# A change to a kernel

A Trainium2 kernel in raw Bass. Each change is traced through the code before it is run; then its result is given, and at the end why.

## The inputs

From the reference program:

~~~python
kernel_name = 'mk_xattn_seq_d4_seqx_r8_53e653'
~~~

The reference program's inputs, by name, type and shape:

~~~text
x: float32 [32, 64, 256]
ctx_2048: float32 [32, 64, 256]
mask_Bx1xSxS2_ff0: float32 [32, 1, 64, 64]
mask_BxS2_ik0: int32 [32, 64]
L0_xattn_Wn: float32 [64, 64]
L0_xattn_bn: float32 [64]
L0_xattn_Wm: float32 [64, 64]
L0_xattn_bm: float32 [64]
L0_xattn_Wl: float32 [64, 64]
L0_xattn_bl: float32 [64]
L0_xattn_Wo: float32 [64, 64]
L0_xattn_bo: float32 [64]
L1_xattn_ln1_scale: float32 [256]
L1_xattn_ln1_offset: float32 [256]
L1_xattn_wq1: float32 [256, 2048]
L1_xattn_bq1: float32 [2048]
L1_xattn_wk1: float32 [256, 2048]
L1_xattn_bk1: float32 [2048]
L1_xattn_wv1: float32 [256, 2048]
L1_xattn_bv1: float32 [2048]
L1_xattn_wo1: float32 [2048, 256]
L1_xattn_bo1: float32 [256]
L1_xattn_bias_k1: float32 [1, 1, 16, 128]
L1_xattn_bias_v1: float32 [1, 1, 16, 128]
L1_xattn_ln2_scale: float32 [256]
L1_xattn_ln2_offset: float32 [256]
L1_xattn_wq2: float32 [256, 2048]
L1_xattn_bq2: float32 [2048]
L1_xattn_wk2: float32 [256, 2048]
L1_xattn_bk2: float32 [2048]
L1_xattn_wv2: float32 [256, 2048]
L1_xattn_bv2: float32 [2048]
L1_xattn_wo2: float32 [2048, 256]
L1_xattn_bo2: float32 [256]
L1_xattn_bias_k2: float32 [1, 1, 16, 128]
L1_xattn_bias_v2: float32 [1, 1, 16, 128]
L1_xattn_ln_mlp_scale: float32 [256]
L1_xattn_ln_mlp_offset: float32 [256]
L1_xattn_w_fc1: float32 [256, 1024]
L1_xattn_b_fc1: float32 [1024]
L1_xattn_w_fc2: float32 [1024, 256]
L1_xattn_b_fc2: float32 [256]
L2_xattn_Wq: float32 [256, 256]
L2_xattn_bq: float32 [256]
L2_xattn_Wk: float32 [256, 64]
L2_xattn_bk: float32 [64]
L2_xattn_Wv: float32 [256, 64]
L2_xattn_bv: float32 [64]
L2_xattn_Wo: float32 [256, 256]
L2_xattn_bo: float32 [256]
L2_xattn_gamma: float32 [256]
L2_xattn_beta: float32 [256]
L3_xattn_q_w: float32 [256, 256]
L3_xattn_q_b: float32 [256]
L3_xattn_kv_w: float32 [256, 512]
L3_xattn_kv_b: float32 [512]
L3_xattn_out_w: float32 [256, 256]
L3_xattn_out_b: float32 [256]
L3_xattn_postnorm_w: float32 [256]
L3_xattn_mlp_w1: float32 [256, 1024]
L3_xattn_mlp_b1: float32 [1024]
L3_xattn_mlp_w2: float32 [1024, 256]
L3_xattn_mlp_b2: float32 [256]
~~~

## The kernel

This version passes the check below. Parts that the changes do not touch are left out, as marked.

~~~python
import concourse.bass as bass
from concourse import mybir
from contextlib import ExitStack
import numpy as np
F32 = mybir.dt.float32
F32R = mybir.dt.float32r
I32 = mybir.dt.int32
ALU = mybir.AluOpType
ACT = mybir.ActivationFunctionType
X_AXIS = mybir.AxisListType.X
B, T, D = 32, 64, 256
P = 128
PAIRS = B * T // P
KT = D // P
TOK = B * T
BLK = 512
NBLK = TOK // BLK
PPB = BLK // P
H1, K1 = 16, 128
HG = 4
# ... lines 21 to 23 left out
BANK, PSUM_BANKS = 512, 8
ds = bass.ds
class Mem:
    def __init__(self, nc, tag, psum=None):
        self.nc, self.tag, self.psum, self.stack, self.banks, self.sems = nc, tag, psum, ExitStack(), 0, []
# ... lines 29 to 38 left out
    def sb(self, name, shape, dt=F32):
        return self.stack.enter_context(self.nc.sbuf_tensor(f"{self.tag}_{name}", shape, dt))
    def ps(self, name, shape=(P, 512)):
        size, at = int(np.prod(shape[1:])), self.banks * BANK
        self.banks += -(-size // BANK)
        assert self.banks <= PSUM_BANKS, name
        view = self.psum[0:shape[0], at:at + size]
        dims = " ".join(f"d{n}" for n in range(len(shape) - 1))
        sizes = {f"d{n}": s for n, s in enumerate(shape[1:])}
        return view.rearrange(f"p ({dims}) -> p {dims}", **sizes) if len(shape) > 2 else view
    def sem(self, name):
        self.sems.append(self.stack.enter_context(self.nc.semaphore(f"{self.tag}_{name}")))
        return self.sems[-1]
# ... lines 52 to 58 left out
def load(nc, sp, loads, arrived):
    if not loads:
        return
    with nc.allow_non_contiguous_dma(reason="biases of interleaved keys and values: 512 words"):
        for dst, src in loads:
            sp.dma_start(dst, src).then_inc(arrived, 16)
    sp.wait_ge(arrived, 16 * len(loads))
# ... lines 66 to 73 left out
        rows = m.sb("rows", [5 * H1, 2, P])
# ... lines 75 to 77 left out
        cols_ps = m.ps("cols_ps", (P, 2, 5 * H1))
# ... lines 79 to 86 left out
        rows_in, cols_psum = m.sem("rows_in"), m.sem("cols_psum")
# ... lines 88 to 111 left out
            def _(pool):
                pool.memset(G.ident[:, :], 0.0).then_inc(ident_zero, 1)
                pool.wait_ge(ident_zero, 1)
                pool.affine_select(out=G.ident[:, :], in_=G.ident[:, :], compare_op=ALU.not_equal, fill=1.0,
                                   base=0, pattern=[[-1, P]], channel_multiplier=1).then_inc(ident_made, 1)
                pool.memset(G.minus_half[:, :], -0.5).then_inc(half_made, 1)
                pool.wait_ge(half_made, 1)
                for t in range(2):
                    for half in range(2):
                        ps = slice(half * PAIRS // 2, (half + 1) * PAIRS // 2)
                        pool.wait_ge(mv_done[t], ps.stop)
                        pool.tensor_scalar(rstd[t][:, ps], mv[t][:, ps, 1], 1e-5, None, ALU.add).then_inc(eps_added[t], 1)
                        pool.wait_ge(eps_added[t], half + 1)
                        pool.tensor_tensor(rstd[t][:, ps], rstd[t][:, ps], G.minus_half[:, 0:PAIRS // 2], ALU.pow).then_inc(rstd_done[t], 1)
# ... lines 126 to 147 left out
            def _(act):
                for p in range(PAIRS):
                    act.wait_ge(transposed, p + 1)
                    act.activation(G.ctx_hi[:, :, p * P:(p + 1) * P], ctx_psum[p % 3][:, :, :], ACT.Copy).then_inc(hi_done, 1)
                act.wait_ge(shift_done, 1)
                for p in range(PAIRS):
                    act.activation(G.xn[:, PAIRS + p, :], G.ctx_tok[:, p, :], ACT.Identity,
                                   bias=shift[:, p:p + 1], scale=rstd[0][:, p:p + 1])
# ... lines 156 to 203 left out
        s_ps = [m.ps(f"s_ps{i}", (P, 2, D)) for i in range(2)]
        t_ps = [m.ps(f"t_ps{i}", (P, 2, D)) for i in range(2)]
        o_ps = m.ps("o_ps", (P, D))
        c_fixed, mix_psum, mix_done, s_psum = (m.sem(n) for n in ("c_fixed", "mix_psum", "mix_done", "s_psum"))
        max_done, exp_done, rsum_done, prob_done = (m.sem(n) for n in ("max_done", "exp_done", "rsum_done", "prob_done"))
        t_psum, t_act, t_dve = (m.sem(n) for n in ("t_psum", "t_act", "t_dve"))
        y_psum, y_done, o_psum, x_done = (m.sem(n) for n in ("y_psum", "y_done", "o_psum", "x_done"))
# ... lines 211 to 213 left out
            def _(pool):
                def body(j, front, back):
                    for q in range(2):
                        if front:
                            u = 2 * j + q
                            if back:
                                pool.wait_ge(y_psum, u - 1)
                            pool.tensor_copy(c_fix[q][:, :], G.ctx_tok[:, ds(u, 1), :]).then_inc(c_fixed, 1)
                body(0, True, False)
                with pool.Fori(1, STEPS) as j:
                    body(j, True, True)
# ... lines 225 to 335 left out
def phase_features(nc, G, tag, src, dst_hi, dst_lo, kind, eps=0.0, scale=None, offset=None,
                   update=False, mlp=None, loads=(), have_stats=True,
                   attention=None):
# ... lines 339 to 355 left out
        arrived = m.sem("arrived")
        if attention:
            i_att, wo_dram, bo_dram = attention
            wo, bo = m.sb("wo", [P, H1, D]), m.sb("bo", [1, D])
# ... lines 360 to 494 left out
                def normalize(b):
                    dve.wait_ge(rstd_done, b + 1)
                    dve.wait_ge(mv_done, PPB * (b + 1))
                    for p in range(PPB * b, PPB * (b + 1)):
                        if kind == "ln":
                            dve.tensor_scalar(normed[:, p, :], src[:, p, :], mv[:, p, 0:1], rstd[:, p:p + 1],
                                              ALU.subtract, ALU.mult).then_inc(normed_done, 1)
                        else:
                            dve.tensor_scalar(normed[:, p, :], src[:, p, :], rstd[:, p:p + 1], None,
                                              ALU.mult).then_inc(normed_done, 1)
# ... lines 505 to 530 left out
class Operands:
    pass
# ... lines 533 to 539 left out
    w.loads = [(w.stage_qk[:, h, n, :, :], w.qk_dram[n][:, :, h * K1:(h + 1) * K1]) for h in range(2) for n in range(2)] + \
              [(w.stage_vo[:, :].rearrange("p (k n) -> p k n", k=KT), w.v_dram[:, :, 0:HG * K1])]
    return w
def phase_layer1_attention(nc, A, G, i, w):
    NI = NG * NBLK
    KP = T + 1
    CHUNKS = HG * PPB
    GROUPS = ((0, 6), (6, 12), (12, 16))
# ... lines 548 to 551 left out
        k_sb = m.sb("k_sb", [P, HG, 2 * PPB, KP])
        v_sb = m.sb("v_sb", [P, PPB, HG * K1])
        pt = m.sb("pt", [P, HG, 2, 2, 2, T])
# ... lines 555 to 560 left out
        rmax, rsum, rinv = (m.sb(n, [P, CHUNKS]) for n in ("rmax", "rsum", "rinv"))
        bp_t = m.sb("bp_t", [P, 2, 2, 2, T])
        q_ps, k_ps = m.ps("q_ps"), m.ps("k_ps")
        s_ps = [m.ps(f"s_ps{n}", (P, b - a, KP)) for n, (a, b) in enumerate(GROUPS)]
        t_ps = [m.ps(f"t_ps{n}", (P, 2, 2, P)) for n in range(2)]
        o_full = m.ps("o_ps")
        v_ps = [q_ps, k_ps]
        flat = [t[:, :, :, :].rearrange("p h a n -> p (h a n)") for t in t_ps]
        c_ps = [q_ps, k_ps, flat[0], flat[1]]
        o_ps = [o_full[:, 0:D], flat[1][:, 0:D]]
# ... lines 571 to 575 left out
        q_psum, k_psum, v_psum, s_psum, t_psum, c_psum, o_psum, bt_psum = (m.sem(n) for n in
            ("q_psum", "k_psum", "v_psum", "s_psum", "t_psum", "c_psum", "o_psum", "bt_psum"))
# ... lines 578 to 580 left out
        max_done, shifted, exp_done, sum_done, inv_done, prob_ready = (m.sem(n) for n in
            ("max_done", "shifted", "exp_done", "sum_done", "inv_done", "prob_ready"))
# ... lines 583 to 587 left out
            def _(sp):
                for g in range(NG):
                    for h in range(2 if g == 0 else 0, HG):
                        sp.wait_ge(wqk_ready, HG * g + h - 1)
                        for n in range(2):
                            head = HG * g + h
                            sp.dma_start(stage_qk[:, h % 2, n, :, :],
                                         w.qk_dram[n][:, :, head * K1:(head + 1) * K1]).then_inc(qk_in[h % 2], 16)
                    if g:
                        sp.wait_ge(wo_ready, g)
                        sp.dma_start(stage_vo[:, :].rearrange("p (k n) -> p k n", k=KT),
                                     w.v_dram[:, :, HG * K1 * g:HG * K1 * (g + 1)]).then_inc(vo_in, 16)
                    sp.wait_ge(wv_ready, g + 1)
                    sp.dma_start(stage_vo[:, :].rearrange("p (h n) -> p h n", h=HG),
                                 w.o_dram[:, HG * g:HG * (g + 1), :]).then_inc(vo_in, 16)
# ... lines 603 to 705 left out
                def context(j):
                    for copied in v_ready:
                        pe.wait_ge(copied, 2 * j + 2)
                    pe.wait_ge(q_ready, HG * min(j + 2, NI))
                    pe.wait_ge(k_ready, HG * min(j + 2, NI))
                    for h in range(HG):
                        pe.wait_ge(pt_ready, 4 * j + 2 * (h // 2) + 2 if h < 2 else 4 * j + 4)
                        for p in range(PPB):
                            mm = pe.matmul(c_ps[h][:, p * P:(p + 1) * P], v_sb[:, p, h * K1:(h + 1) * K1],
                                           pt[:, h, p // 2, p % 2, :, :].rearrange("p u t -> p (u t)"), start=True, stop=True)
                        mm.then_inc(c_psum, 1)
# ... lines 717 to 756 left out
                def exponent(j, group):
                    a, b = GROUPS[group]
                    act.wait_ge(shifted, len(GROUPS) * j + group + 1)
                    act.activation(soft[:, a:b, :], soft[:, a:b, :], ACT.Exp, scale=q_scale).then_inc(exp_done, 1)
# ... lines 761 to 817 left out
                def normalize(j, group):
                    a, b = GROUPS[group]
                    done = len(GROUPS) * j + group + 1
                    dve.wait_ge(exp_done, done)
                    dve.tensor_reduce(rsum[:, a:b], soft[:, a:b, :], X_AXIS, ALU.add).then_inc(sum_done, 1)
                    dve.wait_ge(sum_done, done)
                    dve.reciprocal(rinv[:, a:b], rsum[:, a:b]).then_inc(inv_done, 1)
                    dve.wait_ge(inv_done, done)
                    if j:
                        dve.wait_ge(t_psum, 2 * j)
                    dve.tensor_tensor(prob[:, a:b, :], soft[:, a:b, 0:T],
                                      rinv[:, a:b].unsqueeze(2).to_broadcast([P, b - a, T]), ALU.mult).then_inc(prob_ready, 1)
# ... lines 830 to 840 left out
                def add_output(j, p):
                    pair = PPB * (j % NBLK) + p
                    dve.wait_ge(o_psum, PPB * j + p + 1)
                    dve.tensor_tensor(G.x_res[:, pair, :], o_ps[p % 2], G.x_res[:, pair, :], ALU.add).then_inc(x_added, 1)
                    if last_group(j):
                        dve.wait_ge(x_added, PPB * j + p + 1)
                        dve.bn_stats(G.stats[:, pair, :], G.x_res[:, pair, :])
# ... lines 848 to 873 left out
    w.w_loads = [(w.w1[:, :, :], w1_dram.rearrange("(k p) n -> p k n", p=P)),
                 (w.w2[:, :, :], w2_dram.rearrange("(f p) n -> p f n", p=P))]
    w.small_loads = [(w.b1_rows[:, :], b1_dram.rearrange("(f p) -> f p", p=P)),
                     (w.b2[:, :], b2_dram.rearrange("(o n) -> o n", o=1).partition_broadcast(P))]
# ... lines 878 to 885 left out
def phase_mlp(nc, G, tag, feat_hi, feat_lo, w, func, join_context=False, loads=()):
# ... lines 887 to 895 left out
        arrived, b1_psum, b1_done, b2_added = (m.sem(n) for n in ("arrived", "b1_psum", "b1_done", "b2_added"))
        hid_psum, raw_done, hi_done, act_ready, out_psum, x_done = (m.sem(n) for n in
            ("hid_psum", "raw_done", "hi_done", "act_ready", "out_psum", "x_done"))
        with nc.Block() as block:
            @block.sync
            def _(sp):
                load(nc, sp, loads, arrived)
            @block.gpsimd
            def _(pool):
                for p in range(PAIRS):
                    pool.tensor_tensor(G.x_res[:, p, :], G.x_res[:, p, :], w.b2[:, :], ALU.add).then_inc(b2_added, 1)
                if join_context:
                    for k in range(KT):
                        for q in range(NBLK):
                            whole, hi, lo = (t[:, k, q * BLK:(q + 1) * BLK] for t in (G.ctx_f, G.ctx_hi, G.ctx_lo))
                            pool.tensor_tensor(whole, hi.bitcast(F32), lo.bitcast(F32), ALU.add)
# ... lines 912 to 949 left out
            def _(act):
                act.wait_ge(b1_psum, 1)
                act.activation(b1[:, :], hid_ps[0][:, 0:FT], ACT.Copy).then_inc(b1_done, 1)
                act.wait_ge(b1_done, 1)
                def block_of_tokens(j, first):
                    for f in range(FT):
                        n = FT * j + f
                        act.wait_ge(hid_psum, n + 1)
                        if not first or f >= 2:
                            act.wait_ge(act_ready, n - 1)
                        act.activation(act_raw[f % 2][:, :], hid_ps[f % RING][:, :], func, bias=b1[:, f:f + 1]).then_inc(raw_done, 1)
                block_of_tokens(0, True)
                with act.Fori(1, NBLK) as j:
                    block_of_tokens(j, False)
# ... lines 964 to 986 left out
MAKE_V, SCORE, EXP, NORMALIZE, TURN, VALUES, OUTPUT, ADD = 3, 2, 3, 4, 5, 6, 7, 7
# ... lines 988 to 993 left out
def narrow_operands(m, A, layer):
    two = layer == 2
    w = Operands()
    w.wq = m.sb(f"wq{layer}", [P, KT, D])
    w.wkv = m.sb(f"wkv{layer}", [P, KT, 2, 64] if two else [P, KT, 2 * D])
    w.wo = m.sb(f"wo{layer}", [P, KT, D])
    w.rows = m.sb(f"rows{layer}", [4 if two else 6, P])
    w.o_bias = m.sb(f"o_bias{layer}", [P, D])
    if not two:
        w.mask = m.sb(f"mask{layer}", [P, B * T], I32)
# ... lines 1004 to 1006 left out
        w.loads = [(w.rows[c:c + 1, 64 * g:64 * g + 64].rearrange("o (v d) -> o v d", d=8), q_bias[c:c + 1, g]) for c in range(2) for g in range(2)] + \
# ... lines 1008 to 1013 left out
        bias = name("bo")
    else:
        name = lambda n: A[f"L3_xattn_{n}"]
        kv_bias = name("kv_b").rearrange("(c p w) -> w c p", c=2, w=2)
        w.loads = [(w.rows[0:2, :], name("q_b").rearrange("(c p) -> c p", p=P)),
                   (w.rows[2:4, :], kv_bias[0]), (w.rows[4:6, :], kv_bias[1]),
                   (w.wq[:, :, :], name("q_w").rearrange("(k p) n -> p k n", p=P)),
                   (w.wkv[:, :, :], name("kv_w").rearrange("(k p) n -> p k n", p=P)),
                   (w.wo[:, :, :], name("out_w").rearrange("(k p) n -> p k n", p=P)),
                   (w.mask[:, :], A["mask_BxS2_ik0"].rearrange("(o b) t -> o (b t)", o=1).partition_broadcast(P))]
        bias = name("out_b")
    w.loads.append((w.o_bias[:, :], bias.rearrange("(o n) -> o n", o=1).partition_broadcast(P)))
    return w
def phase_narrow_attention(nc, A, G, layer, w, dst, loads=()):
    two = layer == 2
    GR, NK = (8, 64) if two else (4, 128)
    HD = 8 if two else 16
# ... lines 1031 to 1034 left out
    with Mem(nc, f"l{layer}", G.psum) as m:
        kv_cols = 64 if two else D
        BV = 3 if two else 4
        KC = P if two else D
        wq = m.sb("wq", [P, KT, D]) if two else w.wq
        wk = m.sb("wk", [P, KT, KC])
        wv = m.sb("wv", [P, KT, kv_cols])
        wo = w.wo
        cols = m.sb("cols", [P, 8])
        mask = m.sb("mask", [P, B, NK])
        spread = m.sb("spread", [P, 8])
        odd_even = m.sb("odd_even", [P, 2])
        q_bd = [m.sb(f"q_bd{n}", [P, 2, 2, P] if two else [P, 2, 2, 8 * T]) for n in range(2)]
# ... lines 1048 to 1052 left out
        pt = [m.sb(f"pt{n}", [P, 4, P]) for n in range(2)]
        ot = m.sb("ot", [P, 2, P])
        even_part = m.sb("even_part", [P, T])
        rmax, rsum, rinv = ([m.sb(f"{n}{r}", [P, GR]) for r in range(2)] for n in ("rmax", "rsum", "rinv"))
        s_ps = [m.ps(f"s_ps{n}") for n in range(2)]
        t_ps, c_ps, o_ps = m.ps("t_ps"), m.ps("c_ps", (P, P)), m.ps("o_ps", (P, D))
        q_ps = m.ps("q_ps", (P, 2, P))
        k_ps = m.ps("k_ps", (P, P) if two else (P, 2, 2, P))
        v_ps = m.ps("v_ps", (P, 1 if two else 2, kv_cols))
        mask_in, arrived, spread_made, q_zero, v_zero, bias_added = (m.sem(n) for n in
            ("mask_in", "arrived", "spread_made", "q_zero", "v_zero", "bias_added"))
        w_ready, cols_psum, cols_done, mask_done = (m.sem(n) for n in
            ("w_ready", "cols_psum", "cols_done", "mask_done"))
        vx_ready, q_psum, k_psum, v_psum, q_done, k_done, v_done = (m.sem(n) for n in
            ("vx_ready", "q_psum", "k_psum", "v_psum", "q_done", "k_done", "v_done"))
        s_psum, masked, max_done, shifted, exp_done, sum_done, inv_done, prob_ready = (m.sem(n) for n in
            ("s_psum", "masked", "max_done", "shifted", "exp_done", "sum_done", "inv_done", "prob_ready"))
        t_psum, pt_done, c_psum, even_done, ot_done, o_psum, x_done = (m.sem(n) for n in
# ... lines 1071 to 1074 left out
        with nc.Block() as block:
            @block.sync
            def _(sp):
                if two:
                    for g in range(2):
                        sp.dma_start(mask[64 * g:64 * g + 64, :, :],
                                     A["mask_Bx1xSxS2_ff0"].rearrange("b o q t -> q (b o) t")).then_inc(mask_in, 16)
                load(nc, sp, loads, arrived)
            @block.gpsimd
            def _(pool):
                pool.memset(spread[:, :], 1.0).then_inc(spread_made, 1)
                n = 1
                for base in (0, 64) if two else (0,):
                    for cm, b0, pat in ((1, -base, -HD), (-1, base + HD - 1, HD)):
                        pool.wait_ge(spread_made, n)
                        rows_ = slice(base, base + (64 if two else P))
                        pool.affine_select(out=spread[rows_, :], in_=spread[rows_, :], compare_op=ALU.is_ge, fill=0.0,
                                           base=b0 + cm * base, pattern=[[pat, 8]], channel_multiplier=cm).then_inc(spread_made, 1)
# ... lines 1093 to 1096 left out
                def body(j, front, back):
                    for i, at in unit_slots(j, front, back):
# ... lines 1099 to 1109 left out
                        if i == 1 and at(0):
                            pair = at(0)[0]
# ... lines 1112 to 1115 left out
            def _(pe):
# ... lines 1117 to 1120 left out
                def accumulate(out, products):
                    for n, (a, b) in enumerate(products):
                        mm = pe.matmul(out, a, b, start=(n == 0), stop=(n == len(products) - 1))
                    return mm
                def body(j, front, back):
                    for i, at in unit_slots(j, front, back):
# ... lines 1127 to 1134 left out
                        if at(SCORE):
                            pair, t, par = at(SCORE)
# ... lines 1137 to 1148 left out
                        if i == 0 and at(0):
                            pair = at(0)[0]
                            x_new, ctx = (t[:, :, ds(pair * P, P)] for t in (G.feat_f, G.ctx_f))
# ... lines 1152 to 1164 left out
                        if i == MAKE_V and at(MAKE_V):
                            pair = at(MAKE_V)[0]
# ... lines 1167 to 1171 left out
                            mm.then_inc(v_psum, 1)
                        if at(OUTPUT) and at(OUTPUT)[1] == UNITS - 1:
                            pair = at(OUTPUT)[0]
                            pe.wait_ge(ot_done, UNITS * (pair + 1))
                            pe.wait_ge(x_done, pair + 1)
                            accumulate(o_ps[:, :], [(ot[:, c, :], wo[:, c, :]) for c in range(KT)]).then_inc(o_psum, 1)
                        if at(VALUES):
                            pair, t, par = at(VALUES)
                            n, b, c = UNITS * pair + t, t // 2, t % 2
                            pe.wait_ge(pt_done, n + 1)
                            pe.wait_ge(v_done, pair + 1)
                            wait(pe, ot_done, n)
                            v = v_bd[par][:, b, :] if two else v_bd[par][:, b, c, :]
                            accumulate(c_ps[0:VR, :], [(v[:, VR * q:VR * (q + 1)], pt[t % 2][:, q, :]) for q in range(4)]).then_inc(c_psum, 1)
                skewed(pe, STEPS, body)
            @block.scalar
            def _(act):
                act.wait_ge(cols_psum, 1)
                n_rows = w.rows.shape[0]
                act.activation(cols[:, 0:n_rows], c_ps[:, 0:n_rows], ACT.Copy).then_inc(cols_done, 1)
                act.wait_ge(cols_done, 1)
# ... lines 1193 to 1196 left out
                def body(j, front, back):
                    for i, at in unit_slots(j, front, back):
                        if at(EXP):
                            act.wait_ge(shifted, number(at(EXP)) + 1)
                            tile = soft[at(EXP)[1]]
                            act.activation(tile[:, :, :], tile[:, :, :], ACT.Exp).then_inc(exp_done, 1)
                        if at(TURN):
                            act.wait_ge(t_psum, number(at(TURN)) + 1)
                            act.activation(pt[at(TURN)[1] % 2][:, :, :].rearrange("p q n -> p (q n)"), t_ps[:, :], ACT.Copy).then_inc(pt_done, 1)
                        prep, half = (at(0)[0], at(0)[2]) if at(0) else (None, None)
                        if prep is not None and i == 0 and two:
                            act.wait_ge(q_psum, prep + 1)
                            for c in range(2):
# ... lines 1210 to 1212 left out
                                a.then_inc(q_done, 1)
                        if prep is not None and i == 0 and not two:
                            act.wait_ge(k_psum, prep + 1)
# ... lines 1216 to 1218 left out
                            a.then_inc(k_done, 1)
                        if prep is not None and i == MAKE_V:
                            act.wait_ge(v_psum, prep + 1)
# ... lines 1222 to 1231 left out
                            a.then_inc(v_done, 1)
                        if at(VALUES):
                            n, b, c = number(at(VALUES)), at(VALUES)[1] // 2, at(VALUES)[1] % 2
                            act.wait_ge(c_psum, n + 1)
                            if two:
# ... lines 1237 to 1239 left out
                                a.then_inc(ot_done, 1)
                            else:
                                act.activation(even_part[:, :], c_ps[:, 0:T], ACT.Identity, bias=cols[:, BV + c:BV + c + 1],
                                               scale=odd_even[:, 0:1]).then_inc(even_done, 1)
                skewed(act, STEPS, body)
            @block.vector
            def _(dve):
                if two:
                    for n in range(2):
                        dve.memset(q_bd[n][:, :, :, :], 0.0).then_inc(q_zero, 1)
                for k in range(KT):
                    if two:
                        keys = w.wkv[:, k, 0, :].unsqueeze(1).to_broadcast([P, 2, 64])
# ... lines 1253 to 1256 left out
                    else:
                        kv = w.wkv[:, k, :].rearrange("p (c w) -> p w c", w=2)
                        values = kv[:, 1, :]
                        dve.tensor_copy(wk[:, k, :], kv[:, 0, :])
                    copied = dve.tensor_copy(wv[:, k, :], values)
                copied.then_inc(w_ready, 1)
                dve.memset(rmax[0][:, :], 0.0).then_inc(x_done, 1)
                dve.wait_ge(x_done, 1)
                if not two:
                    dve.wait_ge(spread_made, 3)
                    dve.tensor_reduce(odd_even[:, :], spread[:, :].rearrange("p (h e) -> p e h", e=2), X_AXIS, ALU.add).then_inc(mask_done, 1)
# ... lines 1268 to 1270 left out
                else:
                    dve.tensor_scalar(mask[:, :, 0:T], w.mask[:, :].rearrange("p (b t) -> p b t", b=B), 0, dropped,
                                      ALU.is_equal, ALU.mult).then_inc(mask_done, 1)
                    dve.wait_ge(mask_done, 2)
                dve.wait_ge(spread_made, 5 if two else 3)
                dve.wait_ge(cols_done, 1)
                def make_vx(prep):
                    wait(dve, v_psum, prep)
                    for k in range(KT):
                        for s, src in enumerate((G.ctx_f,) if two else (G.ctx_f, G.feat_f)):
                            tokens = src[:, k, ds(prep * P, P)]
# ... lines 1282 to 1286 left out
                def add_output(pair):
                    dve.wait_ge(o_psum, pair + 1)
                    dve.wait_ge(bias_added, pair + 1)
                    x = dst[:, ds(pair, 1), :]
                    dve.tensor_tensor(x, o_ps[:, :], x, ALU.add).then_inc(x_done, 1)
                def body(j, front, back):
                    for i, at in unit_slots(j, front, back):
                        prep, half = (at(0)[0], at(0)[2]) if at(0) else (None, None)
                        if at(NORMALIZE):
                            n, t = number(at(NORMALIZE)), at(NORMALIZE)[1]
                            dve.wait_ge(exp_done, n + 1)
                            dve.tensor_reduce(rsum[t % 2][:, :], soft[t][:, :, :], X_AXIS, ALU.add).then_inc(sum_done, 1)
                            dve.wait_ge(sum_done, n + 1)
                            wait(dve, prob_ready, n - 1)
                            dve.reciprocal(rinv[t % 2][:, :], rsum[t % 2][:, :]).then_inc(inv_done, 1)
                        if prep is not None and i == 2:
                            make_vx(prep)
                        if at(SCORE):
                            pair, t, _ = at(SCORE)
                            n, b = UNITS * pair + t, t // 2
                            s3 = s_ps[t % 2][:, :].rearrange("p (g t) -> p g t", g=GR)
                            dve.wait_ge(s_psum, n + 1)
                            wait(dve, prob_ready, n - 3)
                            dve.scalar_tensor_tensor(soft[t][:, :, :], s3, score_scale,
                                                     mask[:, ds(2 * pair + b, 1), :].to_broadcast([P, GR, NK]),
                                                     ALU.mult, ALU.add).then_inc(masked, 1)
                            dve.wait_ge(masked, n + 1)
                            wait(dve, shifted, n - 1)
                            dve.tensor_reduce(rmax[t % 2][:, :], soft[t][:, :, :], X_AXIS, ALU.max).then_inc(max_done, 1)
                        if prep is not None and i == 0 and two:
                            dve.wait_ge(k_psum, prep + 1)
                            dve.scalar_tensor_tensor(k_bd[half][:, :, :], k_ps[:, :].unsqueeze(1).to_broadcast([P, 8, P]),
                                                     cols[:, 2:3], spread[:, :].unsqueeze(2).to_broadcast([P, 8, P]),
                                                     ALU.add, ALU.mult).then_inc(k_done, 1)
                        if prep is not None and i < 2 and not two:
                            c = i
                            dve.wait_ge(q_psum, prep + 1)
                            for b in range(2):
                                q = dve.scalar_tensor_tensor(
                                    q_bd[half][:, c, b, :].rearrange("p (h t) -> p h t", h=8),
                                    q_ps[:, c, b * T:(b + 1) * T].unsqueeze(1).to_broadcast([P, 8, T]),
                                    cols[:, c:c + 1], spread[:, :].unsqueeze(2).to_broadcast([P, 8, T]),
                                    ALU.add, ALU.mult)
                            q.then_inc(q_done, 1)
                        if at(ADD) and at(ADD)[1] == UNITS - 1:
                            add_output(at(ADD)[0])
                        if at(VALUES) and not two:
                            n, b, c = number(at(VALUES)), at(VALUES)[1] // 2, at(VALUES)[1] % 2
                            dve.wait_ge(even_done, n + 1)
# ... lines 1336 to 1341 stand in the diff
    G = Global()
    with Mem(nc, "g") as m:
        G.psum = m.stack.enter_context(nc.psum_tensor("psum", [P, PSUM_BANKS * BANK], F32))
        G.x_res = m.sb("x_res", [P, PAIRS, D])
        G.ident = m.sb("ident", [P, P])
        G.minus_half = m.sb("minus_half", [P, 2 * PAIRS])
        G.stats = m.sb("stats", [P, PAIRS, 6])
        G.ctx_f = m.sb("ctx_f", [P, KT, TOK])
        layer2 = narrow_operands(m, A, 2)
        with Mem(nc, "split") as ms:
            G.ctx_hi = ms.sb("ctx_hi", [P, KT, TOK], F32R)
            G.ctx_lo = ms.sb("ctx_lo", [P, KT, TOK], F32R)
            G.cols = ms.sb("cols", [P, 2, 5 * H1])
            G.bvo = ms.sb("bvo", [P, D])
            with Mem(nc, "c") as mc:
                G.ctx_tok = mc.sb("ctx_tok", [P, PAIRS, D])
                G.w_t = mc.sb("w_t", [P, 4, P])
                G.bias0 = mc.sb("bias0", [P, 4])
                G.obias = mc.sb("obias", [P, 1])
                G.xn = mc.sb("xn", [P, 2 * PAIRS, D])
                phase_setup(nc, A, G)
                phase_layer0(nc, A, G)
            G.bias_prob = ms.sb("bias_prob", [P, PAIRS, H1 + 1])
            feat = [ms.sb(n, [P, KT, TOK], F32R) for n in ("feat_hi", "feat_lo")]
            G.feat_hi, G.feat_lo = feat
            for i in (1, 2):
                with Mem(nc, f"w{i}") as mw:
                    w = attention_operands(mw, A, i)
                    phase_features(nc, G, f"ln{i}", G.x_res, *feat, "ln", 1e-5,
                                   A[f"L1_xattn_ln{i}_scale"], A[f"L1_xattn_ln{i}_offset"], loads=w.loads,
                                   attention=(i, A[f"L1_xattn_wo{i}"], A[f"L1_xattn_bo{i}"]))
                    phase_layer1_attention(nc, A, G, i, w)
            with Mem(nc, "m1") as mm:
                mlp = mlp_operands(mm, *(A[f"L1_xattn_{n}"] for n in ("w_fc1", "b_fc1", "w_fc2", "b_fc2")))
                mlp = mlp_split(mm, mlp, loaded=False)
                phase_features(nc, G, "ln3", G.x_res, *feat, "ln", 1e-5,
                               A["L1_xattn_ln_mlp_scale"], A["L1_xattn_ln_mlp_offset"], mlp=mlp)
                phase_mlp(nc, G, "mlp1", *feat, mlp, ACT.Gelu, join_context=True, loads=layer2.loads)
        attn_out = m.sb("attn_out", [P, PAIRS, D])
# ... lines 1381 to 1392 stand in the diff
            phase_features(nc, G, "rms", attn_out, *feat, "rms", 1e-6, A["L3_xattn_postnorm_w"], mlp=mlp, have_stats=False)
            phase_mlp(nc, G, "mlp3", *feat, mlp, ACT.Gelu_apprx_tanh)
        phase_store(nc, G.x_res, out)
def phase_store(nc, src, out):
    with Mem(nc, "st") as m:
        stored = m.sem("stored")
        with nc.Block() as block:
            @block.sync
            def _(sp):
                sp.dma_start(out.rearrange("(p b) t d -> (b t) p d", b=2), src[:, :, :]).then_inc(stored, 16)
                sp.wait_ge(stored, 16)
def kernel(**inputs):
    import numpy as _np
    import concourse.bacc as _bacc
    from concourse import mybir as _mybir
    from concourse.bass_utils import run_bass_kernel_spmd as _run
    nc = _bacc.Bacc("TRN2", target_bir_lowering=False, num_devices=1)
    arrays, args = {}, {}
    for name, value in inputs.items():
        a = _np.ascontiguousarray(value)
        arrays[f"in_{name}"] = a
        args[name] = nc.dram_tensor(f"in_{name}", a.shape, _mybir.dt.from_np(a.dtype), kind="ExternalInput").ap()
    out = nc.dram_tensor("out_0", (B, T, D), F32, kind="ExternalOutput").ap()
    build(nc, args, out)
    r = _run(nc, [arrays], core_ids=[0])
    return r.results[0]["out_0"]
~~~

## The check

Each version is built for the chip and then run in the instruction-level simulator with its race detector on. The run must end, and the outputs must be finite and agree with the reference within bounds. A version can fail by a data race, a semaphore race, a deadlock, NaN or inf, wrong values, a read of memory that it has not written, or a refusal by the build. The simulator fills memory that was never written with NaN and refuses most reads of bytes that still belong to an earlier tile.

## Change 1, to the kernel above

~~~diff
--- before.py
+++ after.py
@@ -1336,6 +1336,312 @@
                             dve.scalar_tensor_tensor(ot[:, c, b * T:(b + 1) * T], c_ps[:, T:2 * T], odd_even[:, 1:2],
                                                      even_part[:, :], ALU.mult, ALU.add).then_inc(ot_done, 1)
                 skewed(dve, STEPS, body)
+def latent_operands(m, A):
+    name = lambda n: A[f"L3_xattn_{n}"]
+    w = Operands()
+    w.wq, w.wkv, w.wo = m.sb("wq3", [P, KT, D]), m.sb("wkv3", [P, KT, 2 * D]), m.sb("wo3", [P, KT, D])
+    w.rows, w.o_bias = m.sb("rows3", [6, P]), m.sb("o_bias3", [P, D])
+    w.mask, w.mask_t = m.sb("mask3", [P, TOK], I32), m.sb("mask_t3", [T, B], I32)
+    kv_bias = name("kv_b").rearrange("(c p w) -> w c p", c=2, w=2)
+    mask = A["mask_BxS2_ik0"]
+    w.loads = [(w.rows[0:2, :], name("q_b").rearrange("(c p) -> c p", p=P)),
+               (w.rows[2:4, :], kv_bias[0]), (w.rows[4:6, :], kv_bias[1]),
+               (w.wq[:, :, :], name("q_w").rearrange("(k p) n -> p k n", p=P)),
+               (w.wkv[:, :, :], name("kv_w").rearrange("(k p) n -> p k n", p=P)),
+               (w.wo[:, :, :], name("out_w").rearrange("(k p) n -> p k n", p=P)),
+               (w.mask[:, :], mask.rearrange("(o b) t -> o (b t)", o=1).partition_broadcast(P)),
+               (w.mask_t[:, :], mask.rearrange("b t -> t b")),
+               (w.o_bias[:, :], name("out_b").rearrange("(o n) -> o n", o=1).partition_broadcast(P))]
+    return w
+def phase_latent_attention(nc, A, G, w, dst, loads=()):
+    NH, HD = 16, 16
+    TILES, ROWS = 4, 32
+    with Mem(nc, "l3", G.psum) as m:
+        wk, wv = m.sb("wk", [P, KT, D]), m.sb("wv", [P, KT, D])
+        cols, bv_wide = m.sb("cols", [P, 6]), m.sb("bv_wide", [P, KT, P])
+        masked, keep = m.sb("masked", [P, TOK]), m.sb("keep", [P, B])
+        spread, own, diag = m.sb("spread", [P, 8]), m.sb("own", [P, 2]), m.sb("diag", [P, 4])
+        pick = m.sb("pick", [P, P], F32R)
+        gap = m.sb("gap", [P, KT, P])
+        q_bd, k_sb = m.sb("q_bd", [P, 2, 2, 2, P]), m.sb("k_sb", [P, 2, 2, 2, P])
+        v_one = m.sb("v_one", [P, 2, 2, NH, HD + 1])
+        rmax, lift = m.sb("rmax", [P, TILES, ROWS]), m.sb("lift", [P, 4, P], F32R)
+        pt = m.sb("pt", [P, TILES, 2, 2, 2, T])
+        rinv, ctx_n, ot = m.sb("rinv", [P, NH]), m.sb("ctx_n", [P, NH, HD]), m.sb("ot", [P, 2, P])
+        s_ps = m.ps("s_ps", (P, TILES, 2, 2, P))
+        k_ps, v_ps, c_bank, q_bank = m.ps("k_ps", (P, 2, 2, P)), m.ps("v_ps", (P, 2, D)), m.ps("c_bank"), m.ps("q_bank")
+        c_ps = c_bank[:, 0:NH * (HD + 1)].rearrange("p (h d) -> p h d", h=NH)
+        ct_ps = c_bank[:, 0:D].rearrange("p (c n) -> p c n", c=2)
+        q_ps = q_bank[:, 0:D].rearrange("p (c n) -> p c n", c=2)
+        mt_ps, cols_ps, bias_ps = q_bank[:, D:D + P], q_bank[:, 0:6], c_bank[:, 0:D]
+        o_ps = k_ps[:, 0, :, :].rearrange("p s n -> p (s n)")
+        arrived, spread_made, own_made, diag_made, pick_made, rmax_zero = (m.sem(n) for n in
+            ("arrived", "spread_made", "own_made", "diag_made", "pick_made", "rmax_zero"))
+        w_ready, cols_psum, cols_done, bv_done, bias_psum, bias_done, masked_done, keep_done = (m.sem(n) for n in
+            ("w_ready", "cols_psum", "cols_done", "bv_done", "bias_psum", "bias_done", "masked_done", "keep_done"))
+        gap_step, chosen, ones_done, bias_added = (m.sem(n) for n in ("gap_step", "chosen", "ones_done", "bias_added"))
+        q_psum, k_psum, v_psum, q_done, k_done, v_done = (m.sem(n) for n in
+            ("q_psum", "k_psum", "v_psum", "q_done", "k_done", "v_done"))
+        a_psum, max_done, mt_psum, lift_done, b_psum, exp_done = (m.sem(n) for n in
+            ("a_psum", "max_done", "mt_psum", "lift_done", "b_psum", "exp_done"))
+        c_psum, inv_done, norm_done, ct_psum, ot_done, o_psum, x_done = (m.sem(n) for n in
+            ("c_psum", "inv_done", "norm_done", "ct_psum", "ot_done", "o_psum", "x_done"))
+        def there(pair):
+            return 0 <= pair < PAIRS
+        def batch(b):
+            return slice(T * b, T * b + T)
+        with nc.Block() as block:
+            @block.sync
+            def _(sp):
+                load(nc, sp, loads, arrived)
+            @block.gpsimd
+            def _(pool):
+                pool.memset(spread[:, :], 1.0).then_inc(spread_made, 1)
+                for n, (cm, b0, pat) in enumerate(((1, 0, -HD), (-1, HD - 1, HD))):
+                    pool.wait_ge(spread_made, n + 1)
+                    pool.affine_select(out=spread[:, :], in_=spread[:, :], compare_op=ALU.is_ge, fill=0.0,
+                                       base=b0, pattern=[[pat, 8]], channel_multiplier=cm).then_inc(spread_made, 1)
+                def choose(p):
+                    cols_ = slice(p * P, (p + 1) * P)
+                    ctx, x_new = G.ctx_f[:, :, cols_], G.feat_f[:, :, cols_]
+                    pool.tensor_tensor(gap[:, :, :], x_new, ctx, ALU.subtract).then_inc(gap_step, 1)
+                    pool.wait_ge(gap_step, 2 * p + 1)
+                    pool.tensor_tensor(gap[:, :, :], gap[:, :, :], masked[:, cols_].unsqueeze(1).to_broadcast([P, KT, P]),
+                                       ALU.mult).then_inc(gap_step, 1)
+                    pool.wait_ge(gap_step, 2 * p + 2)
+                    pool.tensor_tensor(ctx, ctx, gap[:, :, :], ALU.add).then_inc(chosen, 1)
+                    pool.wait_ge(chosen, p + 1)
+                def weigh(p):
+                    if p >= 2:
+                        pool.wait_ge(c_psum, p - 1)
+                    pool.tensor_copy(v_one[:, p % 2, :, :, HD:HD + 1], keep[:, 2 * p:2 * p + 2].unsqueeze(2).unsqueeze(3)
+                                     .to_broadcast([P, 2, NH, 1])).then_inc(ones_done, 1)
+                def residual(p):
+                    pool.tensor_tensor(dst[:, p, :], G.x_res[:, p, :], w.o_bias[:, :], ALU.add).then_inc(bias_added, 1)
+                pool.wait_ge(masked_done, 1)
+                choose(0)
+                choose(1)
+                pool.wait_ge(keep_done, 2)
+                pool.wait_ge(bias_done, 1)
+                for t in range(PAIRS):
+                    weigh(t)
+                    if there(t + 2):
+                        choose(t + 2)
+                    residual(t)
+            @block.tensor
+            def _(pe):
+                def accumulate(out, products):
+                    for n, (a, b) in enumerate(products):
+                        mm = pe.matmul(out, a, b, start=(n == 0), stop=(n == len(products) - 1))
+                    return mm
+                def keys(p):
+                    pe.wait_ge(chosen, p + 1)
+                    if p:
+                        pe.wait_ge(k_done, 2 * p)
+                    if p >= 4:
+                        pe.wait_ge(x_done, p - 3)
+                    for c in range(2):
+                        for s, tokens in enumerate((G.ctx_f, G.feat_f)):
+                            mm = accumulate(k_ps[:, c, s, :], [(wk[:, k, c * P:(c + 1) * P], tokens[:, k, p * P:(p + 1) * P])
+                                                               for k in range(KT)])
+                        mm.then_inc(k_psum, 1)
+                def queries(p):
+                    if p:
+                        pe.wait_ge(q_done, 2 * p)
+                    if p >= 2:
+                        pe.wait_ge(lift_done, p - 1)
+                    for c in range(2):
+                        mm = accumulate(q_ps[:, c, :], [(w.wq[:, k, c * P:(c + 1) * P], G.feat_f[:, k, p * P:(p + 1) * P])
+                                                        for k in range(KT)])
+                    mm.then_inc(q_psum, 1)
+                def own_rows(side, p, c, i, b):
+                    return side[ROWS * i:ROWS * (i + 1), p % 2, c, :, batch(b)]
+                def scores(p):
+                    pe.wait_ge(q_done, 2 * p + 2)
+                    pe.wait_ge(k_done, 2 * p + 2)
+                    if p:
+                        pe.wait_ge(exp_done, 2 * p)
+                    for b in range(2):
+                        for c in range(2):
+                            for i in range(TILES):
+                                mm = pe.matmul(s_ps[:, i, b, c, :].rearrange("p (s t) -> p s t", s=2), own_rows(q_bd, p, c, i, b),
+                                               own_rows(k_sb, p, c, i, b), start=True, stop=True)
+                    mm.then_inc(a_psum, 1)
+                def turn_max(p):
+                    pe.wait_ge(max_done, 2 * p + 2)
+                    pe.wait_ge(q_done, 2 * min(p + 2, PAIRS))
+                    pe.transpose(mt_ps, rmax[:, :, :].rearrange("p i r -> p (i r)"), G.ident[:, :]).then_inc(mt_psum, 1)
+                def turned_scores(p):
+                    pe.wait_ge(lift_done, p + 1)
+                    for i in range(TILES):
+                        rows = slice(ROWS * i, ROWS * (i + 1))
+                        pe.matmul(s_ps[:, i, :, :, :].rearrange("p b c n -> p (b c n)"), pick[rows, :],
+                                  lift[rows, :, :].rearrange("p s n -> p (s n)"), start=True, stop=False)
+                    for b in range(2):
+                        for c in range(2):
+                            for i in range(TILES):
+                                mm = pe.matmul(s_ps[:, i, b, c, :].rearrange("p (h t) -> p h t", h=2), own_rows(k_sb, p, c, i, b),
+                                               own_rows(q_bd, p, c, i, b), start=False, stop=True)
+                    mm.then_inc(b_psum, 1)
+                def values_in(p):
+                    if p:
+                        pe.wait_ge(v_done, 2 * p)
+                    for b in range(2):
+                        for k in range(KT):
+                            for s, tokens in enumerate((G.ctx_f, G.feat_f)):
+                                mm = pe.matmul(v_ps[T * s:T * s + T, b, :], tokens[:, k, p * P + T * b:p * P + T * b + T],
+                                               wv[:, k, :], start=(k == 0), stop=(k == KT - 1))
+                    mm.then_inc(v_psum, 1)
+                def context(p):
+                    pe.wait_ge(exp_done, 2 * p + 2)
+                    pe.wait_ge(v_done, 2 * p + 2)
+                    pe.wait_ge(ones_done, p + 1)
+                    if p:
+                        pe.wait_ge(ot_done, p)
+                    for h in range(NH):
+                        c, i, h2 = h // 8, h % 8 // 2, h % 2
+                        for b in range(2):
+                            mm = pe.matmul(c_ps[batch(b), h, :], pt[:, i, b, c, h2, :], v_one[:, p % 2, b, h, :], start=True, stop=True)
+                    mm.then_inc(c_psum, 1)
+                def turn_context(p):
+                    pe.wait_ge(norm_done, p + 1)
+                    for c in range(2):
+                        mm = pe.transpose(ct_ps[:, c, :], ctx_n[:, 8 * c:8 * c + 8, :].rearrange("p h d -> p (h d)"), G.ident[:, :])
+                    mm.then_inc(ct_psum, 1)
+                def outputs(p):
+                    pe.wait_ge(ot_done, p + 1)
+                    pe.wait_ge(k_done, 2 * min(p + 4, PAIRS))
+                    accumulate(o_ps, [(ot[:, c, :], w.wo[:, c, :]) for c in range(KT)]).then_inc(o_psum, 1)
+                pe.transpose(cols_ps, w.rows[:, :], G.ident[0:6, 0:6]).then_inc(cols_psum, 1)
+                pe.wait_ge(bv_done, 1)
+                accumulate(bias_ps, [(bv_wide[:, c, :], w.wo[:, c, :]) for c in range(KT)]).then_inc(bias_psum, 1)
+                pe.wait_ge(w_ready, 1)
+                pe.wait_ge(cols_done, 1)
+                pe.wait_ge(pick_made, 1)
+                keys(0)
+                queries(0)
+                pe.wait_ge(bias_done, 1)
+                for t in range(PAIRS + 3):
+                    if there(t - 1):
+                        scores(t - 1)
+                        values_in(t - 1)
+                    if there(t - 2):
+                        context(t - 2)
+                    if there(t - 1):
+                        turn_max(t - 1)
+                    if there(t - 3):
+                        outputs(t - 3)
+                    if there(t - 1):
+                        turned_scores(t - 1)
+                    if there(t + 1):
+                        keys(t + 1)
+                        queries(t + 1)
+                    if there(t - 2):
+                        turn_context(t - 2)
+            @block.scalar
+            def _(act):
+                def move_keys(p):
+                    for c in range(2):
+                        act.wait_ge(k_psum, 2 * p + c + 1)
+                        act.activation(k_sb[:, p % 2, c, :, :], k_ps[:, c, :, :], ACT.Identity, bias=cols[:, 2 + c:3 + c]).then_inc(k_done, 1)
+                def move_values(p):
+                    act.wait_ge(v_psum, p + 1)
+                    if p >= 2:
+                        act.wait_ge(c_psum, p - 1)
+                    for b in range(2):
+                        act.activation(v_one[:, p % 2, b, :, 0:HD], v_ps[:, b, :].rearrange("p (h d) -> p h d", h=NH), ACT.Copy,
+                                       scale=keep[:, 2 * p + b:2 * p + b + 1]).then_inc(v_done, 1)
+                def exponent(p):
+                    act.wait_ge(b_psum, p + 1)
+                    for n in (0, 2):
+                        act.activation(pt[:, n:n + 2, :, :, :, :].rearrange("p i b c h t -> p (i b c h t)"),
+                                       s_ps[:, n:n + 2, :, :, :].rearrange("p i b c n -> p (i b c n)"), ACT.Exp,
+                                       scale=1.0 / HD).then_inc(exp_done, 1)
+                act.wait_ge(cols_done, 1)
+                act.wait_ge(keep_done, 2)
+                move_keys(0)
+                for t in range(PAIRS + 1):
+                    if there(t - 1):
+                        move_values(t - 1)
+                        exponent(t - 1)
+                    if there(t + 1):
+                        move_keys(t + 1)
+            @block.vector
+            def _(dve):
+                def maxima(p):
+                    dve.wait_ge(a_psum, p + 1)
+                    for n in (0, 2):
+                        dve.tensor_reduce(rmax[:, n:n + 2, 0:4], s_ps[:, n:n + 2, :, :, :].rearrange("p i b c n -> p i (b c) n"),
+                                          X_AXIS, ALU.max, negate=True).then_inc(max_done, 1)
+                def lift_max(p):
+                    dve.wait_ge(mt_psum, p + 1)
+                    if p:
+                        dve.wait_ge(b_psum, p)
+                    dve.tensor_tensor(lift[:, :, :], mt_ps.unsqueeze(1).to_broadcast([P, 4, P]),
+                                      diag[:, :].unsqueeze(2).to_broadcast([P, 4, P]), ALU.mult).then_inc(lift_done, 1)
+                def normalize(p):
+                    dve.wait_ge(c_psum, p + 1)
+                    dve.reciprocal(rinv[:, :], c_ps[:, :, HD]).then_inc(inv_done, 1)
+                    dve.wait_ge(inv_done, p + 1)
+                    if p:
+                        dve.wait_ge(ct_psum, p)
+                    dve.tensor_tensor(ctx_n[:, :, :], c_ps[:, :, 0:HD], rinv[:, :].unsqueeze(2).to_broadcast([P, NH, HD]),
+                                      ALU.mult).then_inc(norm_done, 1)
+                def add_output(p):
+                    dve.wait_ge(o_psum, p + 1)
+                    dve.wait_ge(bias_added, p + 1)
+                    dve.tensor_tensor(dst[:, p, :], o_ps, dst[:, p, :], ALU.add).then_inc(x_done, 1)
+                def place_queries(p):
+                    dve.wait_ge(q_psum, p + 1)
+                    if p >= 2:
+                        dve.wait_ge(b_psum, p - 1)
+                    for c in range(2):
+                        dve.scalar_tensor_tensor(q_bd[:, p % 2, c, :, :], q_ps[:, c, :].unsqueeze(1).to_broadcast([P, 2, P]),
+                                                 cols[:, c:c + 1], own[:, :].unsqueeze(2).to_broadcast([P, 2, P]),
+                                                 ALU.add, ALU.mult).then_inc(q_done, 1)
+                def move_context(p):
+                    dve.wait_ge(ct_psum, p + 1)
+                    if p:
+                        dve.wait_ge(o_psum, p)
+                    dve.tensor_copy(ot[:, :, :], ct_ps).then_inc(ot_done, 1)
+                dve.memset(rmax[:, :, :], 0.0).then_inc(rmax_zero, 1)
+                dve.tensor_scalar(masked[:, :], w.mask[:, :], 0, None, ALU.is_equal).then_inc(masked_done, 1)
+                dve.tensor_scalar(keep[0:T, :], w.mask_t[:, :], 0, None, ALU.not_equal).then_inc(keep_done, 1)
+                dve.memset(keep[T:P, :], 1.0).then_inc(keep_done, 1)
+                dve.wait_ge(cols_psum, 1)
+                dve.tensor_copy(cols[:, :], cols_ps).then_inc(cols_done, 1)
+                dve.wait_ge(cols_done, 1)
+                dve.tensor_copy(bv_wide[:, :, :], cols[:, 4:6].unsqueeze(2).to_broadcast([P, KT, P])).then_inc(bv_done, 1)
+                for k in range(KT):
+                    kv = w.wkv[:, k, :].rearrange("p (c w) -> p w c", w=2)
+                    dve.tensor_copy(wk[:, k, :], kv[:, 0, :])
+                    copied = dve.tensor_copy(wv[:, k, :], kv[:, 1, :])
+                copied.then_inc(w_ready, 1)
+                dve.tensor_reduce(diag[:, :], G.ident[:, :].rearrange("p (i r) -> p r i", i=TILES)[:, 0:4, :], X_AXIS, ALU.add).then_inc(diag_made, 1)
+                dve.wait_ge(diag_made, 1)
+                dve.tensor_reduce(own[:, 0:1], diag[:, :], X_AXIS, ALU.add).then_inc(own_made, 1)
+                dve.wait_ge(own_made, 1)
+                dve.tensor_copy(pick[:, :], own[:, 0:1].to_broadcast([P, P])).then_inc(pick_made, 1)
+                dve.wait_ge(pick_made, 1)
+                dve.wait_ge(spread_made, 3)
+                dve.tensor_reduce(own[:, :], spread[:, :].rearrange("p (h e) -> p e h", e=2), X_AXIS, ALU.add).then_inc(own_made, 1)
+                dve.wait_ge(own_made, 2)
+                dve.wait_ge(bias_psum, 1)
+                dve.tensor_tensor(w.o_bias[:, :], w.o_bias[:, :], bias_ps, ALU.add).then_inc(bias_done, 1)
+                dve.wait_ge(rmax_zero, 1)
+                place_queries(0)
+                for t in range(PAIRS + 3):
+                    if there(t - 1):
+                        maxima(t - 1)
+                        lift_max(t - 1)
+                    if there(t - 2):
+                        normalize(t - 2)
+                    if there(t - 3):
+                        add_output(t - 3)
+                    if there(t + 1):
+                        place_queries(t + 1)
+                    if there(t - 2):
+                        move_context(t - 2)
 class Global:
     pass
 def build(nc, A, out):
@@ -1381,12 +1687,12 @@
         mlp = mlp_operands(m, *(A[f"L3_xattn_{n}"] for n in ("mlp_w1", "mlp_b1", "mlp_w2", "mlp_b2")))
         with Mem(nc, "narrow") as mn:
             G.feat_f = mn.sb("feat_f", [P, KT, TOK])
-            layer3 = narrow_operands(mn, A, 3)
+            layer3 = latent_operands(mn, A)
             phase_features(nc, G, "ft2", G.x_res, G.feat_f, None, "plain")
             phase_narrow_attention(nc, A, G, 2, layer2, G.x_res, loads=layer3.loads)
             phase_features(nc, G, "ln4", G.x_res, G.feat_f, None, "ln", 1e-6,
                            A["L2_xattn_gamma"], A["L2_xattn_beta"], update=True, have_stats=False)
-            phase_narrow_attention(nc, A, G, 3, layer3, attn_out, loads=mlp.w_loads + mlp.small_loads)
+            phase_latent_attention(nc, A, G, layer3, attn_out, loads=mlp.w_loads + mlp.small_loads)
         with Mem(nc, "three") as mt:
             feat = [mt.sb(n, [P, KT, TOK], F32R) for n in ("feat_hi", "feat_lo")]
             mlp = mlp_split(mt, mlp, loaded=True)
~~~

### Trace

1. The diff in order.
 - Hunk 1a adds `latent_operands`: layer-3 weights, `rows3` [6,128], `mask3`, a new `mask_t3` [64,32] I32, and nine loads.
 - Hunk 1b adds `phase_latent_attention`. PSUM: `s_ps` 2048 words (4 banks), `k_ps` 512, `v_ps` 512, `c_bank`, `q_bank`. Aliases: `mt_ps`, `cols_ps` and `q_ps` in `q_bank`; `c_ps`, `ct_ps` and `bias_ps` in `c_bank`; `o_ps` in `k_ps`. It adds 37 semaphores and five engine streams.
 - Hunk 2 switches layer 3 in `build` to these two functions.

2. Space. Banks: 4+1+1+1+1 = 8, which meets the `PSUM_BANKS` assert. New SBUF tiles are about 40 KiB (masked 8, pt 8, q_bd 4, k_sb 4, v_one 4.25, the rest small). They replace the narrow phase, whose `mask` alone is 16 KiB, beside `soft` and others. The total cannot be formed.

3. Setup writers. `rows3` and the other operands arrive through `loads=layer3.loads` in layer 2's phase, whose `load` waits for all of them. `cols_ps` is [128,6] from [6,128] with a 6x6 identity. `spread_made` reaches 1+2 = 3, as DVE waits. `diag[p,r]` sums `ident[p,32i+r]`, so it is 1 where p%32 == r for r<4. `pick` is then 1 on the first four rows of each group of 32. `own` is rewritten only after `pick_made`. `rmax` columns 4..31 are zeroed by the memset, so the transpose reads no NaN. `keep` is written in both halves before `keep_done` reaches 2.

4. Algebra of the lifted maximum. `maxima` writes -max into `rmax[:, i, (b c)]`; the transpose moves it to row 32i+(b c). `lift` times `diag` keeps row r only in block s=r. The matmul with `pick[rows,:]` therefore gives -max in bank i, columns (b c h t), for every key partition. The four-byte products that follow use `start=False` over columns whose bits that matmul set. Does any `start=True` intervene in the bank? None does before `b_psum`. The four row tiles use banks 0..3, one each, so the row-tile collision does not arise.

5. Mask, values and bias. `ctx + (x_new-ctx)*masked` repeats a new token where the mask is 0, and `keep` gives it weight 0 in both value and denominator. Context partitions 0..63 and new tokens 64..127 agree with `v_ps[T*s:...]`. The two interleaved groups in `values_in` occupy quadrants 0-1 and 2-3, so their starts do not clear each other. The bias product uses the softmax sum of 1. `scale=1.0 / HD` compares with `score_scale`, whose definition is left out, so it stays unjudged.

6. `q_bank`. Can PE write `mt_ps` while DVE reads `q_ps` in the same bank? `turn_max(p)` waits `q_done >= 2*min(p+2, PAIRS)`. At p=0 that is 4, so `place_queries(1)` has finished; at p=15 it is 32. In the other direction, `queries(t+1)` follows `turned_scores(t-1)`, which waited `lift_done >= t`. This bank is guarded both ways.

7. `c_bank`. `context(p)` waits `ot_done >= p`, so the read of `ct_ps` for p-1 is over. `turn_context(p)` waits `norm_done >= p+1`, past both DVE reads. `bias_ps` is closed by `bias_done` before the loop.

8. Slots. `exponent(p)` rewrites `pt` after `b_psum >= p+1`; PE issued `context(p-1)` before that, and matmuls complete in program order per the Trainium skill's TensorE page. `move_keys(t+1)` rewrites the `k_sb` slot of t-1 after `exponent(t-1)` saw `b_psum >= t`. `q_bd` is guarded by `b_psum >= p-1`, `v_one` by `c_psum >= p-1`, and `ot` by `o_psum >= p`.

9. Progress. PE: `keys(0)` needs `chosen` 1, given by Pool after `masked_done`; `bias_done` needs `bias_psum`, and before it on DVE `cols_psum` and Pool's `spread_made` 3. At t=1 `turn_max(0)` needs `q_done` 4, from DVE's t=0. At t=8 `outputs(5)` needs `k_done` 18, from ACT's `move_keys(8)` in its t=7, and `ot_done` 6, from DVE's t=7. At t=16 `outputs(13)` needs `k_done` 32, already reached. The last trip, t=18, only outputs pair 15. No cycle appears.

10. `k_ps` bank. `(P,2,2,P)` is 512 words, so c=0 and c=1 lie in one 2 KiB bank. In `keys`, `mm.then_inc(k_psum, 1)` stands inside `for c in range(2)`. For p=0, PE writes columns 0..255, raises `k_psum` to 1, and goes on with columns 256..511. ACT waits `act.wait_ge(k_psum, 2 * p + c + 1)`, which is 1 for c=0, and then reads `k_ps[:, 0, :, :]`. Does anything hold PE's c=1 matmuls until that read ends? The only waits in `keys` come before the c loop: `chosen`, `k_done >= 2*p` and `x_done`. None lies between c=0 and c=1.

11. Is disjointness enough? The bytes are disjoint, but both accesses cover all four quadrants of the bank. The Trainium skill's PSUM page says a TensorE write and a ScalarE read of one bank and quadrant together raise a collision even at disjoint columns, and it asks for guarding by bank. At p=0 nothing but `cols_done` and `keep_done` may hold ACT, so its read can start right as PE streams four more fp32 matmuls. At p=1 ACT's c=0 read is likewise released at `k_psum` 3 while PE continues to 4. The pattern repeats for all 16 pairs.

12. Other per-half increments. `v_psum` and `q_psum` are raised after their loops, so those banks are whole before a read. `max_done` and `exp_done` cover two banks each, and PE waits for both halves. `o_ps` shares the `k_ps` bank: `outputs(t-3)` waits for `move_keys(t)`, and `keys(t+1)` waits `x_done >= t-2`. Only the key halves are left open.

13. Weighing. Waits, slots and arithmetic close, apart from the unseen score scale. The one unordered pair is PE's write of `k_ps[:, 1]` against ACT's read of `k_ps[:, 0]` in the same bank, first met at pair 0. The forecast is a PSUM bank conflict reported as a data race; the remaining doubt is whether the detector counts disjoint columns of one bank.

Verdict before the run: it fails with a data race (chance of passing: 36 in 100).

### Result

The version was refused by the build.

~~~text
AssertionError: matmul: the stationary operand (lhsT) lowers to [[1024, 32], [128, 2], [1, 64]], which must be a [K, M] pattern with exactly one free dimension (got 3 dims including the partition dim); slice or rearrange lhsT so its free dims merge (the compiler back end: "RHS AP can only have one free dimension")
  line 1695, in build: phase_latent_attention(nc, A, G, layer3, attn_out, loads=mlp.w_loads + mlp.small_loads)
  line 1431, in phase_latent_attention: @block.tensor
  line 1526, in _: scores(t - 1)
  line 1467, in scores: mm = pe.matmul(s_ps[:, i, b, c, :].rearrange("p (s t) -> p s t", s=2), own_rows(q_bd, p, c, i, b),
~~~

## Trying a fix

The message refuses `own_rows(q_bd, p, c, i, b)` as stationary operand in `scores`: 32 partitions, then free dims [128, 2] and [1, 64]. Change 1 allocates `q_bd` as `[P, 2, 2, 2, P]`, and `own_rows` takes both halves of the fourth axis but only `batch(b)`, 64 of the 128 columns of the last. The halves start 128 words apart, so 2 by 64 cannot merge into one dimension of 128. `turned_scores` makes the same slip with `k_sb` as stationary operand. A repair has to lay the batch outside the half in both tiles; each serves as stationary and moving operand, so both layouts, their two writers and `own_rows` change together. `move_keys` is rewritten anyway, so it also gets the wait for both halves of the `k_ps` bank that steps 10 and 11 found missing.

~~~diff
--- before.py
+++ after.py
@@ -1364,5 +1364,5 @@
         pick = m.sb("pick", [P, P], F32R)
         gap = m.sb("gap", [P, KT, P])
-        q_bd, k_sb = m.sb("q_bd", [P, 2, 2, 2, P]), m.sb("k_sb", [P, 2, 2, 2, P])
+        q_bd, k_sb = m.sb("q_bd", [P, 2, 2, 2, 2, T]), m.sb("k_sb", [P, 2, 2, 2, 2, T])
         v_one = m.sb("v_one", [P, 2, 2, NH, HD + 1])
         rmax, lift = m.sb("rmax", [P, TILES, ROWS]), m.sb("lift", [P, 4, P], F32R)
@@ -1456,5 +1456,5 @@
                     mm.then_inc(q_psum, 1)
                 def own_rows(side, p, c, i, b):
-                    return side[ROWS * i:ROWS * (i + 1), p % 2, c, :, batch(b)]
+                    return side[ROWS * i:ROWS * (i + 1), p % 2, c, b, :, :].rearrange("p s t -> p (s t)")
                 def scores(p):
                     pe.wait_ge(q_done, 2 * p + 2)
@@ -1465,5 +1465,5 @@
                         for c in range(2):
                             for i in range(TILES):
-                                mm = pe.matmul(s_ps[:, i, b, c, :].rearrange("p (s t) -> p s t", s=2), own_rows(q_bd, p, c, i, b),
+                                mm = pe.matmul(s_ps[:, i, b, c, :], own_rows(q_bd, p, c, i, b),
                                                own_rows(k_sb, p, c, i, b), start=True, stop=True)
                     mm.then_inc(a_psum, 1)
@@ -1481,5 +1481,5 @@
                         for c in range(2):
                             for i in range(TILES):
-                                mm = pe.matmul(s_ps[:, i, b, c, :].rearrange("p (h t) -> p h t", h=2), own_rows(k_sb, p, c, i, b),
+                                mm = pe.matmul(s_ps[:, i, b, c, :], own_rows(k_sb, p, c, i, b),
                                                own_rows(q_bd, p, c, i, b), start=False, stop=True)
                     mm.then_inc(b_psum, 1)
@@ -1542,7 +1542,10 @@
             def _(act):
                 def move_keys(p):
+                    act.wait_ge(k_psum, 2 * p + 2)
                     for c in range(2):
-                        act.wait_ge(k_psum, 2 * p + c + 1)
-                        act.activation(k_sb[:, p % 2, c, :, :], k_ps[:, c, :, :], ACT.Identity, bias=cols[:, 2 + c:3 + c]).then_inc(k_done, 1)
+                        for b in range(2):
+                            moved = act.activation(k_sb[:, p % 2, c, b, :, :], k_ps[:, c, :, batch(b)], ACT.Identity,
+                                                   bias=cols[:, 2 + c:3 + c])
+                        moved.then_inc(k_done, 1)
                 def move_values(p):
                     act.wait_ge(v_psum, p + 1)
@@ -1597,7 +1600,10 @@
                         dve.wait_ge(b_psum, p - 1)
                     for c in range(2):
-                        dve.scalar_tensor_tensor(q_bd[:, p % 2, c, :, :], q_ps[:, c, :].unsqueeze(1).to_broadcast([P, 2, P]),
-                                                 cols[:, c:c + 1], own[:, :].unsqueeze(2).to_broadcast([P, 2, P]),
-                                                 ALU.add, ALU.mult).then_inc(q_done, 1)
+                        for b in range(2):
+                            placed = dve.scalar_tensor_tensor(
+                                q_bd[:, p % 2, c, b, :, :], q_ps[:, c, batch(b)].unsqueeze(1).to_broadcast([P, 2, T]),
+                                cols[:, c:c + 1], own[:, :].unsqueeze(2).to_broadcast([P, 2, T]),
+                                ALU.add, ALU.mult)
+                        placed.then_inc(q_done, 1)
                 def move_context(p):
                     dve.wait_ge(ct_psum, p + 1)
~~~

With half and token adjacent, every `own_rows` operand merges to one free dimension of 128, and its order still matches the score columns and partitions. Tile sizes stay the same, and `q_done` and `k_done` still rise twice per pair, each on the last of two ordered writes. The stronger `k_psum` wait needs only increments that PE gives without waiting on ACT. The build had not reached the later streams, so another refusal or a value error may show; that keeps the odds moderate. Chance of passing: 66 in 100.

The patched version stopped with an error in the simulator.

~~~text
RuntimeError: I-14998: start=False matmul into psum outside an open accumulation group in that PSUM bank (none started, already stopped, or the data belongs to another group): missing start=True?
~~~

### A second try, on top of the first

The refusal of the operand shape is gone; the simulator now shows an accumulation fault that it hid. I-14998 is a `start=False` matmul into a bank with no open group. In `turned_scores` the `pick` matmul opens one group over all 512 columns of bank i. The first product there, b=0, c=0, has `stop=True` and closes it; the products for the other three b, c pairs then carry `start=False` into a closed group. Only the last product of a bank may stop it. The message names no line, and `values_in`, issued earlier, has a related slip if groups are followed per bank: both sides start at k=0 before either continues, so the second start displaces the first group. Running k inside s, one side at a time, keeps each group whole.

~~~diff
--- before.py
+++ after.py
@@ -1482,5 +1482,5 @@
                             for i in range(TILES):
                                 mm = pe.matmul(s_ps[:, i, b, c, :], own_rows(k_sb, p, c, i, b),
-                                               own_rows(q_bd, p, c, i, b), start=False, stop=True)
+                                               own_rows(q_bd, p, c, i, b), start=False, stop=(b == 1 and c == 1))
                     mm.then_inc(b_psum, 1)
                 def values_in(p):
@@ -1488,8 +1488,7 @@
                         pe.wait_ge(v_done, 2 * p)
                     for b in range(2):
-                        for k in range(KT):
-                            for s, tokens in enumerate((G.ctx_f, G.feat_f)):
-                                mm = pe.matmul(v_ps[T * s:T * s + T, b, :], tokens[:, k, p * P + T * b:p * P + T * b + T],
-                                               wv[:, k, :], start=(k == 0), stop=(k == KT - 1))
+                        for s, tokens in enumerate((G.ctx_f, G.feat_f)):
+                            mm = accumulate(v_ps[T * s:T * s + T, b, :],
+                                            [(tokens[:, k, p * P + T * b:p * P + T * b + T], wv[:, k, :]) for k in range(KT)])
                     mm.then_inc(v_psum, 1)
                 def context(p):
~~~

Each score bank now has one start, three products inside the open group and one product that stops it before `b_psum` rises. Each side of `v_ps` starts and stops before the next begins. Sums, semaphore counts and tile sizes are unchanged, so no new wait arises. What remains is what the stop hid: the exponent, the context sums, and final values that rest on the unseen score scale and on `F32R` rounding of the maximum. Chance of passing: 77 in 100.

The patched version passed the check.

The two runs show that the first try removed the refusal and that both tries together pass; nothing ran on a chip. The layout cures the fault that the build reported. The second try satisfies the simulator's rule for groups: on trn2 it leaves the sums as they were, so it only quiets the check. The `values_in` reorder and the `k_psum` wait were not tested alone. The old order in `values_in` is no slip on trn2: its two groups lie in different quadrants, and the Trainium skill's PSUM page calls such groups of one bank independent. ACT gives up copying one key half while PE fills the other. "Has to" is too strong: splitting each product by half would also do. "Without waiting on ACT" is false: `keys` has `pe.wait_ge(k_done, 2 * p)`, though none between halves.

## Why change 1 failed

The rule that a stationary operand has exactly one free dimension comes from the build's message. Before the change layer 3 ran `phase_narrow_attention`, without `own_rows`. The second rule is the simulator's, as its message puts it: a `start=False` matmul like those here needs a group still open in its bank. On trn2 the Trainium skill's PSUM page gives the last-matmul flag no observable effect, so an early `stop=True` would leave the sums alone there.

On a chip. The build refuses this version, so no program exists and nothing reaches a chip.

The trace in hindsight. No step examined the operands of the score matmuls. Step 4 followed the algebra and the banks of `turned_scores`, and step 8 the slots of `q_bd` and `k_sb`, but neither wrote out the pattern of `own_rows(q_bd, p, c, i, b)`. The output's `.rearrange("p (s t) -> p s t", s=2)` signals that the operands kept a split free dim.

Step 4 also asked whether a `start=True` intervenes before `b_psum`, and did not ask what `stop=True` on the first product does to the products after it. The first try kept that flag and the interleaved starts in `values_in`. The message names no line; its "already stopped" fits the early `stop=True`.

Steps 10 and 11 describe a further hazard, forecast as the first to be met. The printed waits do allow that overlap in the `k_ps` bank, and the PSUM page supports the bank rule, but the build stopped before any simulation. In the patched version `move_keys` waits `act.wait_ge(k_psum, 2 * p + 2)` ahead of both halves, so no run shows whether the detector would report it. Step 13 took that overlap for the only fault, and its forecast of a data race was false: the build refused the operand pattern first.

To carry over. When a change adds matmuls on slices of a multi-dimensional tile, write out step and count for each stationary operand and confirm that its free dims merge into one, and follow start and stop through each bank, before studying synchronization.
